# A change to a kernel

A Trainium2 kernel in raw Bass. Each change is traced through the code before it is run; then its result is given, and at the end why.

## The inputs

From the reference program:

~~~python
kernel_name = 'mk_early_fusion_d1_tok_img768_r4_1a9aac'
~~~

The reference program's inputs, by name, type and shape:

~~~text
x: float32 [2, 3, 64, 64]
txt: float32 [2, 128, 192]
L0_tok_W0: float32 [64, 48]
L0_tok_b0: float32 [64]
L0_tok_W1: float32 [64, 192]
L0_tok_b1: float32 [64]
L0_tok_W2: float32 [64, 768]
L0_tok_b2: float32 [64]
L0_tok_Wf: float32 [192, 192]
L0_tok_bf: float32 [192]
L0_tok_idx0: int32 [4096]
L0_tok_idx1: int32 [1024]
L0_tok_idx2: int32 [256]
L0_attn_w_qkv: float32 [192, 576]
L0_attn_b_qkv: float32 [576]
L0_attn_w_out: float32 [192, 192]
L0_attn_b_out: float32 [192]
L0_ffn_w_router: float32 [4, 192]
L0_ffn_gamma1: float32 [192]
L0_ffn_beta1: float32 [192]
L0_ffn_w1: float32 [1344, 192]
L0_ffn_b1: float32 [1344]
L0_ffn_w2: float32 [384, 960]
L0_ffn_b2: float32 [384]
~~~

## The kernel

This version passes the check below. Parts that the changes do not touch are left out, as marked.

~~~python
from contextlib import ExitStack
import numpy as np
import concourse.bass as bass
from concourse import mybir
F32 = mybir.dt.float32
F32R = mybir.dt.float32r
BF16 = mybir.dt.bfloat16
U32 = mybir.dt.uint32
ALU = mybir.AluOpType
ACT = mybir.ActivationFunctionType
AX_X = mybir.AxisListType.X
P = 128
B = 2
IMG = 64
CH = 3
GP = 16
EMBED = 64
D = 192
# ... lines 19 to 21 left out
SEQ = IMG_TOK + TXT_TOK
TOK = B * SEQ
NT = TOK // P
TB = SEQ // P
H = 12
HD = D // H
SLOT = 64
PAIRS = H // 2
HEADS = B * H
GROUP = 4
GROUPS = HEADS // GROUP
STEPS = HEADS // 2
AHEAD = 4
LAST = STEPS + 1
PROBS = 8
VS = 32
RING = 3
# ... lines 39 to 44 stand in the diff
CAP = SEQ // 2
ORDER = (2, 5, 0, 3, 1, 4)
BLOCKS = [0, 24, 48, 96, 192]
KC = MT + 2
SMALL = 512 + E * P + D + 1
def constants():
    def interp(n_in):
        pos = np.clip((np.arange(IMG_TOK) + 0.5) * (n_in / IMG_TOK) - 0.5, 0, n_in - 1)
        i0 = np.floor(pos).astype(int)
        i1 = np.minimum(i0 + 1, n_in - 1)
# ... lines 55 to 68 left out
    at = 512 + E * P
# ... lines 70 to 96 left out
def output_due(step):
    return (step - 3) // 2 if step % 2 == 1 and 3 <= step <= STEPS + 1 else None
def turn_order():
    order = [("in", t) for t in range(NT)] + [("A0", t) for t in range(TB)]
# ... lines 101 to 107 stand in the diff
    use_at = [{u: n for n, u in enumerate(uses[layer])} for layer in range(2)]
    turn_at = {u: n for n, u in enumerate(turn_order())}
    with ExitStack() as ctx:
        def sb(name, shape, dt=F32):
            return ctx.enter_context(nc.sbuf_tensor(name, shape, dt))
        def sem(name):
            return ctx.enter_context(nc.semaphore(name))
        psum = ctx.enter_context(nc.psum_tensor("psum", [P, 8, 512], F32))
        wide_sb = sb("wide_sb", [P, P + 512 + 16])
        small_sb = sb("small_sb", [P, SMALL])
        eye = wide_sb[:, 0:P]
        interp1 = wide_sb[:, P:P + 512]
        interp2 = small_sb[0:32, 0:512]
        eye_bf = sb("eye_bf", [P, P], BF16)
        pick_col = sb("pick_col", [P, 15], BF16)
        spread = sb("spread", [3 * E, E, P], BF16)
        masks = sb("masks", [E, D + 1], BF16)
# ... lines 125 to 136 stand in the diff
        wout_b = sb("wout_b", [D2 + 1, D])
        wr_a = sb("wr_a", [P, E])
        wr_b = sb("wr_b", [D2, E])
# ... lines 140 to 142 left out
        fc1_b = sb("fc1_b", [D2 + 1, MLP])
        fc2_sb = sb("fc2_sb", [P, KC, D])
        gelu = sb("gelu", [P, MT, TOK])
# ... lines 146 to 153 stand in the diff
        turned2 = sb("turned2", [96, 8, B, 16])
        level1 = sb("level1", [P, EMBED])
        level2 = sb("level2", [32, EMBED])
        levels = gelu[0:EMBED, 0:2, :].rearrange("p c n -> p (c n)").rearrange("p (l n) -> p l n", l=3)
        fc2_b = gelu[:, 4:MT, :].rearrange("p c n -> p (c n)").rearrange("p (c d) -> p c d", c=KC)
        hid = sb("hid", [P, NT, D])
        xn = sb("xn", [P, NT, D])
        stats = sb("stats", [P, NT, 6])
        mv = sb("mv", [P, NT, 2])
        var_eps = sb("var_eps", [P, NT])
        rstd = sb("rstd", [P, NT])
        half = sb("half", [P, NT])
        x_a = sb("x_a", [P, TOK])
        x_b = sb("x_b", [D2 + 1, TOK])
        nat_q = sb("nat_q", [P, 2, H, SLOT])
        nat_k = sb("nat_k", [P, 2, H, SLOT])
        q_t = sb("q_t", [P, PAIRS, TOK], F32R)
        k_t = sb("k_t", [P, PAIRS, TOK], F32R)
        v_sb = sb("v_sb", [P, NT, H, VS])
# ... lines 173 to 204 left out
        in_tok = sem("in_tok")
# ... lines 206 to 210 left out
        got1 = sem("got1")
        got2 = sem("got2")
        got0 = [sem(f"got0_{part}") for part in range(2)]
# ... lines 214 to 219 stand in the diff
        dve_done = sem("dve_done")
        mv_ready = sem("mv_ready")
        rstd_ready = sem("rstd_ready")
        xn_ready = sem("xn_ready")
        y_ready = sem("y_ready")
        pe_turn = sem("pe_turn")
        turned = sem("turned")
        qkv_done = sem("qkv_done")
        high_ready = sem("high_ready")
        low_ready = sem("low_ready")
        stack_psum = sem("stack_psum")
        stack_ready = sem("stack_ready")
        stack_ready_v = sem("stack_ready_v")
# ... lines 233 to 258 left out
        hin_ready = sem("hin_ready")
# ... lines 260 to 266 left out
        fc2_done = sem("fc2_done")
        z_ready = sem("z_ready")
        stored = sem("stored")
# ... lines 270 to 275 stand in the diff
            sp.dma_start(ix2[:], idx2).then_inc(in_idx, 16)
            sp.dma_start(ix0[:], idx0).then_inc(in_idx, 16)
            for b in range(B):
                sp.dma_start(hid[:, TB * b + TB - 1, :], txt[b]).then_inc(in_txt, 16)
            sp.dma_start(wide_sb[:], wide).then_inc(in_wide, 16)
# ... lines 281 to 289 stand in the diff
            sp.dma_start(wr_b[:], wr[P:]).then_inc(in_out, 16)
            sp.dma_start(gb_a[:], gb[0:P]).then_inc(in_out, 16)
            sp.dma_start(gb_b[:], gb[P:]).then_inc(in_out, 16)
            sp.dma_start(fc1_a[:], fc1[0:P, 0:MLP]).then_inc(in_fc1, 16)
            sp.dma_start(fc1_b[:], fc1[P:, 0:MLP]).then_inc(in_fc1, 16)
            for half, dst in enumerate((fc2_sb, fc2_b)):
                cols = slice(half * D, (half + 1) * D)
                sp.dma_start(dst[:, 0:KC - 1, :], fc2[0:(KC - 1) * P, cols].rearrange("(c p) d -> p c d", p=P)).then_inc(in_fc2, 16)
                sp.dma_start(dst[0:D2 + 1, KC - 1, :], fc2[(KC - 1) * P:, cols]).then_inc(in_fc2, 16)
            sp.wait_ge(qkv_done, NT)
            sp.dma_start(wqkv_a[:], fc1[0:P, MLP:]).then_inc(in_qkv, 16)
            sp.dma_start(wqkv_b[:], fc1[P:, MLP:]).then_inc(in_qkv, 16)
            for layer in range(2):
                for g in range(GROUPS):
                    sp.wait_ge(rows_ready, layer * GROUPS + g + 1)
# ... lines 305 to 308 left out
            for t in range(NT):
                b, p = divmod(t, TB)
                sp.wait_ge(z_ready, t + 1)
                sp.dma_start(out[b, p * P:(p + 1) * P, :], z[:, t, :]).then_inc(stored, 16)
            sp.wait_ge(stored, 16 * NT)
        @block.gpsimd
        def _(pool):
            pool.wait_ge(in_idx, 48)
            def gather(dst, rows, index, done):
                nc.gpsimd.indirect_dma_start(
                    out=dst, out_offset=None, in_=rows,
                    in_offset=bass.IndirectOffsetOnAxis(ap=index, axis=0)).then_inc(done, 16)
            def root(n, tiles):
                pool.wait_ge(mv_ready, n + 1)
# ... lines 323 to 334 stand in the diff
                    pool.wait_ge(weight_ready, B)
                    for t in range(NT):
                        pool.wait_ge(mlp_copied, t + 1)
                        pool.tensor_tensor(mlp[:, t, :], mlp[:, t, :], weight_d[:, t, :], ALU.mult).then_inc(mlp_weighted, 1)
                        pool.wait_ge(mlp_weighted, t + 1)
                        pool.tensor_tensor(acc[:, t, :], acc[:, t, :], mlp[:, t, :], ALU.add).then_inc(mlp_added, 1)
                if layer == 0:
                    root(3, slice(0, TB))
                    root(4, slice(0, TB))
                if layer == 0:
                    root(5, slice(TB, NT))
                    root(6, slice(TB, NT))
        @block.tensor
        def _(pe):
            mm = nc.tensor.matmul
            def coarse_levels():
# ... lines 351 to 356 stand in the diff
                last.then_inc(pe_tok, 1)
                pe.wait_ge(apart, 2)
                for b in range(B):
                    last = nc.tensor.transpose(psum[0:96, 1, b * P:(b + 1) * P], own2[:, b].rearrange("p j c -> p (j c)"), eye)
                last.then_inc(pe_tok, 1)
                pe.wait_ge(ev_tok, 1)
                for jh in range(2):
                    last = mm(psum[:, 2, 0:EMBED], turned1[:, jh].rearrange("p b g -> p (b g)"), w1_sb[:, jh, :],
                              start=jh == 0, stop=jh == 1)
                last.then_inc(pe_tok, 1)
                pe.wait_ge(ev_tok, 2)
                for jh in range(8):
                    last = mm(psum[0:32, 3, 0:EMBED], turned2[:, jh].rearrange("p b g -> p (b g)"), w2_sb[:, jh, :],
                              start=jh == 0, stop=jh == 7)
                last.then_inc(pe_tok, 1)
                pe.wait_ge(ev_tok, 3)
# ... lines 373 to 448 stand in the diff
                            if f == 0:
# ... lines 450 to 458 stand in the diff
                pe.wait_ge(gelu_ready, B * MT)
                for c in range(MT):
                    last = mm(psum[:, bank, 0:D], gelu[:, c, t * P:(t + 1) * P], fc2_sb[:, c, :],
                              start=c == 0, stop=c == MT - 1)
                last.then_inc(mlp_done, 1)
            def turn_next(src, kind, t):
                n = turn_at[kind, t]
                if kind == "X":
                    pe.wait_ge(xn_ready, NT + t + 1)
                if kind == "Y":
                    pe.wait_ge(y_ready, t + 1)
                if n - 3 >= turn_at["A0", 0]:
                    pe.wait_ge(turned, n - 2)
                turn(src, t, 3 + n % 3, pe_turn)
            def logits(b):
                for t in range(b * TB, (b + 1) * TB):
                    pe.wait_ge(turned, turn_at["X", t] + 1)
                    tok = slice(t * P, (t + 1) * P)
# ... lines 477 to 509 left out
            def feed_forward_up(b, f):
                n = b * MT + f
                pe.wait_ge(hin_ready, b + 1)
                if n >= 2:
                    pe.wait_ge(gelu_ready, n - 1)
                tok = slice(b * SEQ, (b + 1) * SEQ)
# ... lines 516 to 518 left out
            def attention(layer):
                def free_ring_bank(use):
# ... lines 521 to 528 left out
                    elif before[0] == "T":
                        pe.wait_ge(turned, turn_at[f"A{layer}", before[1]] + 1)
# ... lines 531 to 535 left out
                        pe.wait_ge(rows_ready, layer * GROUPS + before[1] + 1)
                def scores_for_max(pair, qt):
                    b, p = divmod(pair, PAIRS)
# ... lines 539 to 546 stand in the diff
                def turn_maxima(g):
                    free_ring_bank(("M", g))
                    pe.wait_ge(max_ready, tile_count(layer, 2 * g + 1, TB - 1, 1))
                    for qt in range(TB):
                        last = nc.tensor.transpose(psum[0:GROUP, bank_of[layer]["M", g], qt * P:(qt + 1) * P],
                                                   neg_max[:, g % 3, qt, :], eye)
                    last.then_inc(rows_psum, 1)
                def scores_for_exp(pair, kt):
                    b, p = divmod(pair, PAIRS)
                    if pair % 2 == 0 and kt == 0:
                        pe.wait_ge(rows_in[layer][pair // 2], 16 * GROUP // 2)
# ... lines 558 to 581 left out
                def project_output(t, bank):
                    w_a, w_b, done = ((wout_a[:], wout_b[:], proj_done),
                                      (fc2_sb[:, MT, :], fc2_sb[0:D2 + 1, MT + 1, :], fc2_done))[layer]
                    tok = slice(t * P, (t + 1) * P)
                    pe.wait_ge(turned, turn_at[f"A{layer}", t] + 1)
                    mm(psum[:, bank, 0:D], att_a[:, tok], w_a, start=True, stop=False)
                    mm(psum[:, bank, 0:D], att_b[:, tok], w_b, start=False, stop=True).then_inc(done, 1)
                pe.wait_ge(stack_ready, 2 * NT * (layer + 1))
                pe.wait_ge(stack_ready_v, NT * (layer + 1))
                for step in range(-AHEAD, LAST + 1):
# ... lines 592 to 608 left out
                    if 0 <= t < TB:
                        free_ring_bank(("T", t))
                        pe.wait_ge(norm_ready, layer * GROUPS + GROUPS // B)
# ... lines 612 to 616 left out
                if layer == 0:
                    for t in range(TB):
                        turn_next(xn, "X", t)
# ... lines 620 to 624 left out
                for t in range(TB, NT):
                    if t + 1 < NT:
                        turn_next(att, f"A{layer}", t + 1)
                    if t >= TB + 2:
                        pe.wait_ge((hid_ready, z_ready)[layer], t - 1)
# ... lines 630 to 641 stand in the diff
            pe.wait_ge(hid_ready, NT)
            spread_gates(0)
            for n in range(E * TB):
                count(0, n)
            for t in range(TB, NT):
                turn_next(xn, "X", t)
            logits(1)
            pe.wait_ge(gate_all_ready, E)
            for n in range(8):
                keep_clock(0)
# ... lines 652 to 656 left out
            pe.wait_ge(turned, turn_at["Y", NT - 1] + 1)
            for f in range(MT):
# ... lines 659 to 661 left out
                if f == 1:
                    spread_gates(1)
                if f >= MT - E:
# ... lines 665 to 688 stand in the diff
                act.wait_ge(pe_turn, turn_at[kind, t] + 1)
                act.activation(dst_a[:, tok], psum[:, bank, 0:P], ACT.Copy)
                act.activation(dst_b[0:D2, tok], psum[0:D2, bank, P:2 * P], ACT.Copy).then_inc(turned, 1)
            def copy_expert_input(t):
                tok = slice(t * P, (t + 1) * P)
                n = turn_at["Y", t]
                act.wait_ge(pe_turn, n + 1)
                act.activation(x_a[:, tok], psum[:, 3 + n % 3, 0:P], ACT.Identity, scale=gb_a[:, 0:1], bias=gb_a[:, 1:2])
                act.activation(x_b[0:D2, tok], psum[0:D2, 3 + n % 3, P:2 * P], ACT.Identity,
                               scale=gb_b[:, 0:1], bias=gb_b[:, 1:2]).then_inc(turned, 1)
# ... lines 699 to 702 left out
            def copy_gate_rows(b):
                act.wait_ge(parts_psum, b + 1)
                act.activation(gate_rows[:, b * TB:(b + 1) * TB],
                               psum[0:3 * E, 7, 0:TB * P // 2].bitcast(BF16).rearrange("p (t b) -> p t b", b=P),
                               ACT.Copy).then_inc(gate_rows_ready, 1)
            def copy_gate_all(b):
                for e in range(E):
                    act.wait_ge(spread_done, b * E + e + 1)
                    act.activation(gate_all[:, b, e, :], psum[:, e % 2, 0:SEQ], ACT.Copy).then_inc(gate_all_ready, 1)
# ... lines 712 to 715 left out
            def stacks(layer, t):
                tile = ORDER[t] if layer == 0 else t
                for u in (0, 2):
                    n = 3 * (layer * NT + t) + u
                    act.wait_ge(stack_psum, n + 1)
# ... lines 721 to 749 stand in the diff
                        if 0 <= step < STEPS:
                            for a in range(2):
                                n = tile_count(layer, step, i, a) - 1
# ... lines 753 to 756 left out
                                act.activation(prob[:, head % PROBS, i, :], psum[:, 3 + n % 4, 0:SEQ], ACT.Exp,
                                               scale=float(HD) ** -0.5).then_inc(exp_ready, 1)
                        if i == 0 and maxima_due(step) is not None:
# ... lines 760 to 765 left out
                            act.activation(max_row[:, g % 2, :], psum[0:GROUP, bank_of[layer]["M", g], 0:SEQ],
                                           ACT.Copy).then_inc(rows_ready, 1)
                        if i == 0 and output_due(step) is not None:
                            g = output_due(step)
                            act.wait_ge(av_done, layer * GROUPS + g + 1)
                            act.activation(out_t[:, g % 2, :], psum[0:GROUP * VS, 7, 0:SEQ], ACT.Copy).then_inc(out_t_ready, 1)
                    if layer == 1 and 0 <= step + AHEAD < NT:
                        t = step + AHEAD
                        act.wait_ge(mlp_done, t + 1)
                        act.activation(mlp[:, t, :], psum[:, bank_of[layer]["F", t], 0:D], ACT.Copy).then_inc(mlp_copied, 1)
                    t = step - TURN_STEP
                    if 0 <= t < TB:
                        copy_turned(f"A{layer}", t, bank_of[layer]["T", t], att_a, att_b)
                if layer == 0:
                    for t in range(TB):
                        copy_turned("X", t, 3 + turn_at["X", t] % 3, xf_a, xf_b)
                    for t in range(TB):
                        copy_expert_input(t)
                    exp_logits(0)
# ... lines 785 to 796 stand in the diff
            for t in range(TB, NT):
                copy_turned("X", t, 3 + turn_at["X", t] % 3, xf_a, xf_b)
            for t in range(TB, NT):
                copy_expert_input(t)
            exp_logits(1)
            for f in range(MT):
                gelus(0, f)
                if f == 0:
# ... lines 805 to 811 stand in the diff
            chain = [0]
            def link(instruction):
                chain[0] += 1
                instruction.then_inc(dve_done, 1)
                dve.wait_ge(dve_done, chain[0])
            dve.memset(half[:], -0.5)
            def add_halves():
                dve.wait_ge(in_fc2, 64)
# ... lines 820 to 845 stand in the diff
                    dve.tensor_scalar(dst[:, t, :], src[:, t, :], mv[:, t, 0:1], rstd[:, t:t + 1],
                                      ALU.subtract, ALU.mult).then_inc(ready, 1)
            def add_residual(t, bank):
                dve.wait_ge(proj_done, t + 1)
                dve.tensor_tensor(hid[:, t, :], psum[:, bank, 0:D], hid[:, t, :], ALU.add).then_inc(hid_ready, 1)
            def second_norm(b):
                tiles = range(b * TB, (b + 1) * TB)
                normalised(3 + 2 * b, hid, xn, xn_ready, tiles)
                dve.wait_ge(xn_ready, NT + (b + 1) * TB)
                dve.tensor_tensor(acc[:, b * TB:(b + 1) * TB], hid[:, b * TB:(b + 1) * TB], xn[:, b * TB:(b + 1) * TB], ALU.add)
                moments(xn, 1e-6, tiles)
            def form_output(t, bank):
                dve.wait_ge(fc2_done, t + 1)
                link(dve.tensor_tensor(z[:, t, :], psum[:, bank, 0:D], weight_d[:, t, :], ALU.mult))
                dve.tensor_tensor(z[:, t, :], z[:, t, :], acc[:, t, :], ALU.add).then_inc(z_ready, 1)
            def middle_stack(layer, t):
                tile = ORDER[t] if layer == 0 else t
                n = 3 * (layer * NT + t) + 1
                dve.wait_ge(stack_psum, n + 1)
                for dst, pair, i in ((q_t, 4, 0), (k_t, 0, 2)):
# ... lines 866 to 880 stand in the diff
            def attention(layer):
                def normalise(g):
                    b, h0 = divmod(g * GROUP, H)
# ... lines 884 to 886 left out
                    o = psum[:, bank_of[layer]["O", g], 0:TB * P].rearrange("p (q h d) -> p q h d", q=TB, h=GROUP)
                    link(dve.reciprocal(den[:, g % 2], o[:, :, :, HD]))
                    dst = att[:, TB * b:TB * (b + 1), h0 * HD:(h0 + GROUP) * HD].rearrange("p q (h d) -> p q h d", h=GROUP)
                    dve.tensor_tensor(dst, o[:, :, :, 0:HD],
                                      den[:, g % 2].rearrange("p q (h o) -> p q h o", o=1).to_broadcast([P, TB, GROUP, HD]),
                                      ALU.mult).then_inc(norm_ready, 1)
                for step in range(-AHEAD, LAST + 1):
                    pair = step + AHEAD
                    for i in range(TB):
                        if pair < STEPS:
                            g, half_of = divmod(pair, 2)
                            for a in range(2):
                                dve.wait_ge(s1_done, tile_count(layer, pair, i, a))
# ... lines 900 to 922 left out
            dve.memset(nat_k[:], 1.0).then_inc(consts_ready, 1)
            dve.memset(v_sb[:, 0:TB], 0.0)
            normalised(0, hid, xn, xn_ready, range(2, NT, TB))
            dve.memset(v_sb[:, TB:NT], 0.0).then_inc(v_zeroed, 1)
# ... lines 927 to 929 left out
            dve.wait_ge(in_tok, 112)
# ... lines 931 to 936 left out
            dve.tensor_copy(own1[:], gat1[:].rearrange("p j (b c) -> p b j c", b=B)).then_inc(apart, 1)
            dve.wait_ge(got2, 2 * 16)
            dve.tensor_copy(own2[:], gat2[:].rearrange("p j (b c) -> p b j c", b=B)).then_inc(apart, 1)
            dve.wait_ge(pe_tok, 1)
            dve.tensor_copy(turned1[:], psum[0:96, 0, 0:B * P].rearrange("p (b j g) -> p j b g", b=B, j=2)).then_inc(ev_tok, 1)
            dve.wait_ge(pe_tok, 2)
            dve.tensor_copy(turned2[:], psum[0:96, 1, 0:B * P].rearrange("p (b j g) -> p j b g", b=B, j=8)).then_inc(ev_tok, 1)
            dve.wait_ge(pe_tok, 3)
            dve.tensor_copy(level1[:], psum[:, 2, 0:EMBED]).then_inc(ev_tok, 1)
# ... lines 946 to 954 stand in the diff
                tiles = slice(b * TB, (b + 1) * TB)
                g, total = gate[:, tiles], gsum[:, tiles]
                wide_of = lambda one: one.rearrange("p (t o) -> p t o", o=1).to_broadcast([P, TB, E])
                dve.wait_ge(logits_done, b + 1)
                logits = psum[:, 6 + b, b * TB * E:(b + 1) * TB * E].rearrange("p (t e) -> p t e", e=E)
                link(dve.tensor_reduce(top[:, tiles], logits, AX_X, ALU.max))
                dve.tensor_tensor(g, logits, wide_of(top[:, tiles]), ALU.subtract).then_inc(logits_in, 1)
                dve.wait_ge(exp4_ready, b + 1)
                link(dve.tensor_reduce(total, g, AX_X, ALU.add))
                link(dve.reciprocal(total, total))
# ... lines 965 to 969 left out
                dve.tensor_copy(part[:, tiles, 2, :], rest[:, tiles, 1, :]).then_inc(parts_ready, 1)
# ... lines 971 to 991 left out
            def expert_input(b, bank):
                tok = slice(b * SEQ, (b + 1) * SEQ)
                dve.wait_ge(turned, turn_at["Y", (b + 1) * TB - 1] + 1)
                dve.wait_ge(coef_psum, b + 1)
                dve.tensor_tensor(x_a[:, tok], x_a[:, tok], psum[:, bank, 0:SEQ], ALU.mult)
                dve.tensor_tensor(x_b[:, tok], x_b[:, tok], psum[0:D2 + 1, bank + 1, 0:SEQ], ALU.mult).then_inc(hin_ready, 1)
            def output_weights(b):
                tiles = slice(b * TB, (b + 1) * TB)
# ... lines 1000 to 1029 left out
def kernel(x, txt, L0_tok_W0, L0_tok_b0, L0_tok_W1, L0_tok_b1, L0_tok_W2, L0_tok_b2, L0_tok_Wf, L0_tok_bf,
# ... lines 1031 to 1034 left out
    a = {k: np.asarray(v) for k, v in locals().items() if k not in ("bacc", "run_bass_kernel_spmd")}
    x = a["x"]
    def patches(p):
        h = IMG // p
        t = x.reshape(B, CH, h, p, h, p).transpose(2, 4, 0, 3, 5, 1)
        return t.reshape(h * h, B * p * p * CH)
    def index(name, shape, order):
# ... lines 1042 to 1059 stand in the diff
        "wr": a["L0_ffn_w_router"].T,
        "gb": np.stack([a["L0_ffn_gamma1"], a["L0_ffn_beta1"]], axis=1),
        "fc1": bias(a["L0_ffn_w1"].T, a["L0_ffn_b1"]),
        "fc2": bias(a["L0_ffn_w2"].T, a["L0_ffn_b2"]),
        "wide": wide, "small": small,
    }
    arrays = {k: np.ascontiguousarray(v) for k, v in arrays.items()}
    nc = bacc.Bacc("TRN2", target_bir_lowering=False, num_devices=1)
    args = [nc.dram_tensor(k, v.shape, mybir.dt.from_np(v.dtype), kind="ExternalInput").ap() for k, v in arrays.items()]
    out = nc.dram_tensor("out", (B, SEQ, D), F32, kind="ExternalOutput").ap()
# ... lines 1070 to 1072 left out
~~~

## The check

Each version is built for the chip and then run in the instruction-level simulator with its race detector on. The run must end, and the outputs must be finite and agree with the reference within bounds. A version can fail by a data race, a semaphore race, a deadlock, NaN or inf, wrong values, a read of memory that it has not written, or a refusal by the build. The simulator fills memory that was never written with NaN and refuses most reads of bytes that still belong to an earlier tile.

## Change 1, to the kernel above

~~~diff
--- before.py
+++ after.py
@@ -39,6 +39,7 @@
 TURN_STEP = STEPS // 2 + 2
 LN2_STEP = STEPS
 LN3_STEP = STEPS + 1
+ROOT_FIRST = 28
 MLP = 4 * D
 MT = MLP // P
 E = 4
@@ -101,7 +102,7 @@
     order += [("X", t) for t in range(TB)] + [("Y", t) for t in range(TB)] + [("A0", t) for t in range(TB, NT)]
     order += [("X", t) for t in range(TB, NT)] + [("Y", t) for t in range(TB, NT)]
     return order + [("A1", t) for t in range(NT)]
-def early_fusion(nc, rows0, rows1, rows2, idx0, idx1, idx2, w0, w1, w2, tok_bias, wf, bf, txt,
+def early_fusion(nc, rows0, rows1, rows2, idx0, idx1, idx2, w0, w1, w2, b0, tok_bias, wf, txt,
                  wqkv, wout, wr, gb, fc1, fc2, wide, small, out):
     uses = [ring_uses(layer) for layer in range(2)]
     bank_of = [{u: n % RING for n, u in enumerate(uses[layer])} for layer in range(2)]
@@ -125,12 +126,13 @@
         ix0 = sb("ix0", [P, 32], U32)
         ix1 = sb("ix1", [P, 8], U32)
         ix2 = sb("ix2", [P, 2], U32)
-        w0_sb = sb("w0_sb", [48, EMBED])
+        w0_sb = sb("w0_sb", [EMBED, B, 96])
+        w0f = sb("w0f", [96, B, D])
+        b0_sb = sb("b0_sb", [EMBED + 1, P])
         w1_sb = sb("w1_sb", [96, 2, EMBED])
         w2_sb = sb("w2_sb", [96, 8, EMBED])
         tok_bias_sb = sb("tok_bias_sb", [EMBED, 3])
-        wf_sb = sb("wf_sb", [EMBED, 3, D])
-        bf_sb = sb("bf_sb", [P, D])
+        wf_sb = sb("wf_sb", [EMBED + 1, 3, D])
         wqkv_a = sb("wqkv_a", [P, 3 * D])
         wqkv_b = sb("wqkv_b", [D2 + 1, 3 * D])
         wout_a = sb("wout_a", [P, D])
@@ -146,8 +148,7 @@
         gat0 = sb("gat0", [P, 32, 6])
         gat1 = sb("gat1", [P, 8, 24])
         gat2 = sb("gat2", [P, 2, 96])
-        turned0 = sb("turned0", [48, B, 2, P])
-        own0 = sb("own0", [P, 2, B, GP, CH])
+        turned0 = sb("turned0", [96, 2, P])
         own1 = sb("own1", [P, B, 8, 12])
         own2 = sb("own2", [P, B, 2, 48])
         turned1 = sb("turned1", [96, 2, B, 64])
@@ -214,6 +215,12 @@
         consts_ready = sem("consts_ready")
         v_zeroed = sem("v_zeroed")
         apart = sem("apart")
+        folded = sem("folded")
+        image_turned = sem("image_turned")
+        image_done = sem("image_done")
+        image_copied = sem("image_copied")
+        v_done = sem("v_done")
+        v_copied = sem("v_copied")
         pe_tok = sem("pe_tok")
         ev_tok = sem("ev_tok")
         ev_level = sem("ev_level")
@@ -270,6 +277,8 @@
         block = ctx.enter_context(nc.Block())
         def tile_count(layer, pair, i, a):
             return (layer * STEPS + pair) * 2 * TB + 2 * i + a + 1
+        def v_bank(layer, t):
+            return 2 + layer * (t % 2)
         @block.sync
         def _(sp):
             sp.dma_start(ix1[:], idx1).then_inc(in_idx, 16)
@@ -281,9 +290,8 @@
             sp.dma_start(wqkv_a[:], wqkv[0:P]).then_inc(in_qkv, 16)
             sp.dma_start(wqkv_b[:], wqkv[P:]).then_inc(in_qkv, 16)
             for dst, src in ((small_sb, small), (w1_sb, w1), (w2_sb, w2), (w0_sb, w0),
-                             (tok_bias_sb, tok_bias), (wf_sb, wf)):
+                             (tok_bias_sb, tok_bias), (wf_sb, wf), (b0_sb, b0)):
                 sp.dma_start(dst[:], src).then_inc(in_tok, 16)
-            sp.dma_start(bf_sb[:], bf[0:1, :].to_broadcast([P, D])).then_inc(in_tok, 16)
             sp.dma_start(wout_a[:], wout[0:P]).then_inc(in_out, 16)
             sp.dma_start(wout_b[:], wout[P:]).then_inc(in_out, 16)
             sp.dma_start(wr_a[:], wr[0:P]).then_inc(in_out, 16)
@@ -323,12 +331,14 @@
                 pool.tensor_tensor(rstd[:, tiles], var_eps[:, tiles], half[:, tiles], ALU.pow).then_inc(rstd_ready, 1)
             for j in range(8):
                 gather(gat1[:, j, :], rows1, ix1[:, j:j + 1], got1)
-            root(0, slice(2, NT, TB))
+                if j == 1:
+                    root(0, slice(2, NT, TB))
             for j in range(2):
                 gather(gat2[:, j, :], rows2, ix2[:, j:j + 1], got2)
             for j in range(32):
                 gather(gat0[:, j, :], rows0, ix0[:, j:j + 1], got0[j // GP])
-            root(1, slice(0, NT, TB))
+                if j == ROOT_FIRST:
+                    root(1, slice(0, NT, TB))
             root(2, slice(1, NT, TB))
             for layer in range(2):
                 if layer == 1:
@@ -351,6 +361,9 @@
                 for done, n in ((high_ready, 4), (low_ready, 2), (stack_ready, 4), (stack_ready_v, 2)):
                     pe.wait_ge(done, n)
                 pe.wait_ge(in_tok, 112)
+                for b in range(B):
+                    last = mm(psum[0:96, 6, b * D:(b + 1) * D], w0_sb[:, b, :], wf_sb[0:EMBED, 0, :], start=True, stop=True)
+                last.then_inc(folded, 1)
                 pe.wait_ge(apart, 1)
                 for b in range(B):
                     last = nc.tensor.transpose(psum[0:96, 0, b * P:(b + 1) * P], own1[:, b].rearrange("p j c -> p (j c)"), eye)
@@ -373,76 +386,99 @@
                 mm(psum[0:EMBED, 4, :], level1[:], interp1, start=True, stop=True).then_inc(pe_tok, 1)
                 pe.wait_ge(ev_tok, 4)
                 mm(psum[0:EMBED, 5, :], level2[:], interp2, start=True, stop=True).then_inc(pe_tok, 1)
-            def image_part(gt):
-                done = 2 * (gt + 1)
-                pe.wait_ge(apart, 3 + gt)
-                pe.wait_ge(stack_ready_v, done)
-                for b in range(B):
-                    last = nc.tensor.transpose(psum[0:48, 6, b * P:(b + 1) * P],
-                                               own0[:, gt, b].rearrange("p j c -> p (j c)"), eye)
-                last.then_inc(pe_tok, 1)
-                pe.wait_ge(ev_level, 3 + 2 * gt)
-                pe.wait_ge(stack_ready, 2 * done)
-                mm(psum[0:EMBED, 7, 0:B * P], w0_sb[:], turned0[:, :, gt, :], start=True, stop=True).then_inc(pe_tok, 1)
-                pe.wait_ge(ev_level, 4 + 2 * gt)
-                pe.wait_ge(high_ready, 2 * done)
-                pe.wait_ge(low_ready, done)
+                pe.wait_ge(ev_level, 2)
+            def image_base(gt):
+                if gt:
+                    pe.wait_ge(image_copied, gt)
+                mm(psum[:, 3, 0:B * D], b0_sb[:], wf_sb[:, 0:1, :].to_broadcast([EMBED + 1, B, D]), start=True, stop=False)
                 for b in range(B):
                     n = 2 * b + gt
-                    for lv in range(3):
-                        last = mm(psum[:, b, 0:D], levels[:, lv, n * P:(n + 1) * P], wf_sb[:, lv, :],
-                                  start=lv == 0, stop=lv == 2)
-                    last.then_inc(pe_tok, 1)
+                    at = psum[:, 3, b * D:(b + 1) * D]
+                    for lv in range(1, 3):
+                        mm(at, levels[:, lv - 1, n * P:(n + 1) * P], wf_sb[0:EMBED, lv, :], start=False, stop=False)
+            def turn_image(gt):
+                pe.wait_ge(got0[gt], GP * 16)
+                if gt:
+                    pe.wait_ge(turned, 2 + 2 * gt)
+                nc.tensor.transpose(psum[0:96, 4, 0:P], gat0[:, GP * gt:GP * (gt + 1), :].rearrange("p j c -> p (j c)"),
+                                    eye).then_inc(image_turned, 1)
+            def image_pixels(gt):
+                pe.wait_ge(ev_level, 3 + gt)
+                mm(psum[:, 3, 0:B * D], turned0[:, gt, :], w0f[:], start=False, stop=True).then_inc(image_done, 1)
             def turn(src, t, bank, done):
                 nc.tensor.transpose(psum[:, bank, 0:P], src[:, t, 0:P], eye)
                 nc.tensor.transpose(psum[0:D2, bank, P:2 * P], src[:, t, P:D], eye).then_inc(done, 1)
-            def project(layer, first, end):
-                wa, wb, at = wqkv_a, wqkv_b, 0
-                def stack_copied(n, u):
-                    if u == 1:
-                        pe.wait_ge(stack_ready_v, n + 1)
-                    else:
-                        pe.wait_ge(stack_ready, 2 * n + (u > 0) + 1)
-                def stacks(t):
-                    pe.wait_ge(high_ready, 2 * (layer * NT + t + 1))
-                    pe.wait_ge(low_ready, layer * NT + t + 1)
-                    for u in range(3):
-                        if layer * NT + t >= 1:
-                            stack_copied(layer * NT + t - 1, u)
-                        for i in range(4):
-                            c = 4 * u + i
-                            nat = (nat_q, nat_k)[c // PAIRS]
-                            pair = c % PAIRS
-                            last = nc.tensor.transpose(
-                                psum[:, 5 + u, i * P:(i + 1) * P],
-                                nat[:, t % 2, 2 * pair:2 * pair + 2, :], eye)
-                        last.then_inc(stack_psum, 1)
-                def turn_input(t):
-                    pe.wait_ge(xn_ready, t + 1)
-                    if t >= 1:
-                        pe.wait_ge(turned, t)
-                    turn(xn, ORDER[t], 4, pe_turn)
+            def stack_copied(n, u):
+                if u == 1:
+                    pe.wait_ge(stack_ready_v, n + 1)
+                else:
+                    pe.wait_ge(stack_ready, 2 * n + (u > 0) + 1)
+            def stacks(layer, t):
+                pe.wait_ge(high_ready, 2 * (layer * NT + t + 1))
+                pe.wait_ge(low_ready, layer * NT + t + 1)
+                for u in range(3):
+                    if layer * NT + t >= 1:
+                        stack_copied(layer * NT + t - 1, u)
+                    for i in range(4):
+                        c = 4 * u + i
+                        nat = (nat_q, nat_k)[c // PAIRS]
+                        pair = c % PAIRS
+                        last = nc.tensor.transpose(
+                            psum[:, 5 + u, i * P:(i + 1) * P],
+                            nat[:, t % 2, 2 * pair:2 * pair + 2, :], eye)
+                    last.then_inc(stack_psum, 1)
+            def turn_input(t):
+                pe.wait_ge(xn_ready, t + 1)
+                if t >= 1:
+                    pe.wait_ge(turned, t)
+                if t >= 4:
+                    pe.wait_ge(ev_level, 4)
+                turn(xn, ORDER[t], 4, pe_turn)
+            def project_tile(layer, t):
+                n = layer * NT + t
                 if layer == 0:
-                    turn_input(first)
-                for t in range(first, end):
-                    if layer == 0:
-                        if t + 1 < end:
-                            turn_input(t + 1)
-                        pe.wait_ge(turned, t + 1)
-                    else:
-                        pe.wait_ge(hin_ready, t // TB + 1)
-                    if t >= 2:
-                        pe.wait_ge(high_ready, 2 * (layer * NT + t - 1))
-                        pe.wait_ge(low_ready, layer * NT + t - 1)
-                    tile = ORDER[t] if layer == 0 else t
-                    tok = slice(tile * P, (tile + 1) * P)
-                    for bank, w in ((2 * (t % 2), slice(at, at + 2 * D)),
-                                    (2 * (t % 2) + 1, slice(at + 2 * D, at + 3 * D))):
-                        n = w.stop - w.start
-                        mm(psum[:, bank, 0:n], x_a[:, tok], wa[:, w], start=True, stop=False)
-                        last = mm(psum[:, bank, 0:n], x_b[:, tok], wb[:, w], start=False, stop=True)
-                    last.then_inc(qkv_done, 1)
-                    if layer == 1 and t == 1:
+                    pe.wait_ge(turned, t + 1)
+                else:
+                    pe.wait_ge(hin_ready, t // TB + 1)
+                tile = ORDER[t] if layer == 0 else t
+                tok = slice(tile * P, (tile + 1) * P)
+                if n >= 1:
+                    pe.wait_ge(v_copied, n - layer)
+                bank = v_bank(layer, t)
+                mm(psum[:, bank, 0:D], x_a[:, tok], wqkv_a[:, 2 * D:3 * D], start=True, stop=False)
+                mm(psum[:, bank, 0:D], x_b[:, tok], wqkv_b[:, 2 * D:3 * D], start=False, stop=True).then_inc(v_done, 1)
+                if t >= 2:
+                    pe.wait_ge(high_ready, 2 * (n - 1))
+                    pe.wait_ge(low_ready, n - 1)
+                mm(psum[:, t % 2, 0:2 * D], x_a[:, tok], wqkv_a[:, 0:2 * D], start=True, stop=False)
+                mm(psum[:, t % 2, 0:2 * D], x_b[:, tok], wqkv_b[:, 0:2 * D], start=False, stop=True).then_inc(qkv_done, 1)
+            def project_text():
+                turn_input(0)
+                turn_input(1)
+                project_tile(0, 0)
+                project_tile(0, 1)
+                stacks(0, 0)
+                stacks(0, 1)
+            def project_images():
+                turn_input(2)
+                turn_input(3)
+                project_tile(0, 2)
+                project_tile(0, 3)
+                image_base(1)
+                stacks(0, 2)
+                turn_image(1)
+                stacks(0, 3)
+                image_pixels(1)
+                turn_input(4)
+                turn_input(5)
+                project_tile(0, 4)
+                project_tile(0, 5)
+                stacks(0, 4)
+                stacks(0, 5)
+            def project_experts():
+                for t in range(NT):
+                    project_tile(1, t)
+                    if t == 1:
                         coefficients(1, 6)
                         for f in range(MT):
                             feed_forward_up(1, f)
@@ -450,9 +486,9 @@
                                 turn_chosen()
                         pe.wait_ge(weight_ready, B)
                         pe.wait_ge(gelu_ready, B * MT)
-                    if t > first:
-                        stacks(t - 1)
-                stacks(end - 1)
+                    if t >= 1:
+                        stacks(1, t - 1)
+                stacks(1, NT - 1)
             def keep_clock(bank):
                 mm(psum[:, bank, 0:256], eye, wide_sb[:, 0:256], start=True, stop=True)
             def feed_forward_down(t, bank):
@@ -539,8 +575,6 @@
                     for a in range(2):
                         rows = slice(SLOT * a, SLOT * a + 3 * HD)
                         free_ring_bank(("S", pair, qt, a))
-                        if qt == a == 0:
-                            keep_clock(bank_of[layer]["S", pair, qt, a])
                         mm(psum[:, bank_of[layer]["S", pair, qt, a], 0:SEQ],
                            q_t[rows, p, b * SEQ + qt * P:b * SEQ + (qt + 1) * P],
                            k_t[rows, p, b * SEQ:(b + 1) * SEQ], start=True, stop=True).then_inc(s1_done, 1)
@@ -630,12 +664,12 @@
                     project_output(t, t % 2)
             pe.wait_ge(in_qkv, 32)
             pe.wait_ge(in_wide, 16)
-            project(0, 0, 2)
+            project_text()
             coarse_levels()
-            image_part(0)
-            project(0, 2, 4)
-            image_part(1)
-            project(0, 4, 6)
+            image_base(0)
+            turn_image(0)
+            image_pixels(0)
+            project_images()
             pe.wait_ge(in_out, 96)
             attention(0)
             gates_to_rows(0)
@@ -665,24 +699,21 @@
                     for n in range(TB):
                         count(1, TB * (f - MT + E) + n)
             pe.wait_ge(in_qkv, 64)
-            project(1, 0, NT)
+            project_experts()
             attention(1)
         @block.scalar
         def _(act):
             def coarse_levels():
-                act.wait_ge(pe_tok, 5)
+                act.wait_ge(folded, 1)
+                act.activation(w0f[:], psum[0:96, 6, 0:B * D].rearrange("p (b d) -> p b d", b=B), ACT.Copy)
                 act.wait_ge(in_tok, 112)
-                act.activation(levels[:, 1, :], psum[0:EMBED, 4, :], ACT.Identity, bias=tok_bias_sb[:, 1:2]).then_inc(ev_level, 1)
-                act.wait_ge(pe_tok, 6)
-                act.activation(levels[:, 2, :], psum[0:EMBED, 5, :], ACT.Identity, bias=tok_bias_sb[:, 2:3]).then_inc(ev_level, 1)
-            def image_part(gt):
-                act.wait_ge(pe_tok, 7 + 4 * gt)
-                act.activation(turned0[:, :, gt, :], psum[0:48, 6, 0:B * P].rearrange("p (b n) -> p b n", b=B),
-                               ACT.Copy).then_inc(ev_level, 1)
-                act.wait_ge(pe_tok, 8 + 4 * gt)
-                act.activation(levels[:, 0, :].rearrange("p (b g n) -> p b g n", b=B, g=2)[:, :, gt, :],
-                               psum[0:EMBED, 7, 0:B * P].rearrange("p (b n) -> p b n", b=B),
-                               ACT.Identity, bias=tok_bias_sb[:, 0:1]).then_inc(ev_level, 1)
+                for lv in range(1, 3):
+                    act.wait_ge(pe_tok, 4 + lv)
+                    act.activation(levels[:, lv - 1, :], psum[0:EMBED, 3 + lv, :], ACT.Identity,
+                                   bias=tok_bias_sb[:, lv:lv + 1]).then_inc(ev_level, 1)
+            def turned_image(gt):
+                act.wait_ge(image_turned, gt + 1)
+                act.activation(turned0[:, gt, :], psum[0:96, 4, 0:P], ACT.Copy).then_inc(ev_level, 1)
             def copy_turned(kind, t, bank, dst_a, dst_b):
                 tile = ORDER[t] if kind == "in" else t
                 tok = slice(tile * P, (tile + 1) * P)
@@ -721,29 +752,51 @@
                     pair = 0 if u == 0 else 2
                     act.activation((q_t if u == 0 else k_t)[:, pair:pair + 4, tile * P:(tile + 1) * P],
                                    psum[:, 5 + u, :].rearrange("p (a b) -> p a b", b=P), ACT.Copy).then_inc(stack_ready, 1)
-            def project(layer, first, end):
-                if layer == 0:
-                    copy_turned("in", first, 4, x_a, x_b)
-                for t in range(first, end):
-                    if layer == 0 and t + 1 < end:
-                        copy_turned("in", t + 1, 4, x_a, x_b)
-                    act.wait_ge(qkv_done, layer * NT + t + 1)
-                    if t == 0:
-                        act.wait_ge(consts_ready, 1)
-                    if layer * NT + t >= 2:
-                        act.wait_ge(stack_psum, 3 * (layer * NT + t - 1))
-                    src = psum[:, 2 * (t % 2), 0:2 * D].rearrange("p (s h d) -> p s h d", s=2, h=H)
-                    for s, nat, slots in ((0, nat_q, (0, 2)), (1, nat_k, (0, 1))):
-                        dst = nat[:, t % 2].bitcast(F32R)
-                        for n, slot in enumerate(slots):
-                            last = act.activation(dst[:, :, slot * HD:(slot + 1) * HD], src[:, s], ACT.Copy)
-                        last.then_inc(high_ready, 1)
-                    if layer == 1 and t == 1:
+            def high_parts(layer, t):
+                n = layer * NT + t
+                act.wait_ge(qkv_done, n + 1)
+                if n == 0:
+                    act.wait_ge(consts_ready, 1)
+                if n >= 2:
+                    act.wait_ge(stack_psum, 3 * (n - 1))
+                src = psum[:, t % 2, 0:2 * D].rearrange("p (s h d) -> p s h d", s=2, h=H)
+                for s, nat, slots in ((0, nat_q, (0, 2)), (1, nat_k, (0, 1))):
+                    dst = nat[:, t % 2].bitcast(F32R)
+                    for slot in slots:
+                        last = act.activation(dst[:, :, slot * HD:(slot + 1) * HD], src[:, s], ACT.Copy)
+                    last.then_inc(high_ready, 1)
+            def copy_input(t):
+                copy_turned("in", t, 4, x_a, x_b)
+            def project_text():
+                copy_input(0)
+                copy_input(1)
+                high_parts(0, 0)
+                high_parts(0, 1)
+                stacks(0, 0)
+                stacks(0, 1)
+            def project_images():
+                copy_input(2)
+                copy_input(3)
+                high_parts(0, 2)
+                high_parts(0, 3)
+                stacks(0, 2)
+                turned_image(1)
+                stacks(0, 3)
+                copy_input(4)
+                copy_input(5)
+                high_parts(0, 4)
+                high_parts(0, 5)
+                stacks(0, 4)
+                stacks(0, 5)
+            def project_experts():
+                for t in range(NT):
+                    high_parts(1, t)
+                    if t == 1:
                         for f in range(MT):
                             gelus(1, f)
-                    if t > first:
-                        stacks(layer, t - 1)
-                stacks(layer, end - 1)
+                    if t >= 1:
+                        stacks(1, t - 1)
+                stacks(1, NT - 1)
             def attention(layer):
                 for step in range(-AHEAD, LAST + 1):
                     for i in range(TB):
@@ -785,12 +838,10 @@
                 for t in range(TB, NT):
                     kind = f"A{layer}"
                     copy_turned(kind, t, 3 + turn_at[kind, t] % 3, att_a, att_b)
-            project(0, 0, 2)
+            project_text()
             coarse_levels()
-            image_part(0)
-            project(0, 2, 4)
-            image_part(1)
-            project(0, 4, 6)
+            turned_image(0)
+            project_images()
             attention(0)
             copy_gate_rows(0)
             copy_gate_all(0)
@@ -805,7 +856,7 @@
                     copy_gate_rows(1)
                 if f == 1:
                     copy_gate_all(1)
-            project(1, 0, NT)
+            project_experts()
             attention(1)
         @block.vector
         def _(dve):
@@ -820,26 +871,28 @@
                 dve.tensor_tensor(fc2_sb[:, 0:KC - 1, :], fc2_sb[:, 0:KC - 1, :], fc2_b[:, 0:KC - 1, :], ALU.add)
                 link(dve.tensor_tensor(fc2_sb[0:D2 + 1, KC - 1, :], fc2_sb[0:D2 + 1, KC - 1, :],
                                        fc2_b[0:D2 + 1, KC - 1, :], ALU.add))
-            def image_part(gt):
-                dve.wait_ge(got0[gt], GP * 16)
-                dve.tensor_copy(own0[:, gt], gat0[:, GP * gt:GP * (gt + 1), :].rearrange("p j (b c) -> p b j c", b=B))\
-                   .then_inc(apart, 1)
+            def image_norm(gt):
+                tiles = range(gt, NT, TB)
+                dve.wait_ge(image_done, gt + 1)
                 for b in range(B):
-                    dve.wait_ge(pe_tok, 9 + 4 * gt + b)
-                    last = dve.tensor_tensor(hid[:, TB * b + gt, :], psum[:, b, 0:D], bf_sb[:], ALU.add)
+                    last = dve.bn_stats(stats[:, TB * b + gt, :], psum[:, 3, b * D:(b + 1) * D])
                 link(last)
-                moments(hid, 1e-5, range(gt, NT, TB))
-                normalised(1 + gt, hid, xn, xn_ready, range(gt, NT, TB))
-            def moments(src, eps, tiles):
-                for t in tiles:
-                    last = dve.bn_stats(stats[:, t, :], src[:, t, :])
-                link(last)
+                settle(1e-5, tiles)
+                dve.tensor_copy(hid[:, gt:NT:TB, :], psum[:, 3, 0:B * D].rearrange("p (b d) -> p b d", b=B)).then_inc(image_copied, 1)
+                dve.wait_ge(image_copied, gt + 1)
+                normalised(1 + gt, hid, xn, xn_ready, tiles)
+            def settle(eps, tiles):
                 for t in tiles:
                     last = dve.bn_aggr(mv[:, t, :], stats[:, t, :])
                 link(last)
                 span = slice(tiles[0], tiles[-1] + 1, tiles[1] - tiles[0])
                 dve.tensor_scalar(var_eps[:, span], mv[:, span, 1], eps, None,
                                   ALU.add).then_inc(mv_ready, 1)
+            def moments(src, eps, tiles):
+                for t in tiles:
+                    last = dve.bn_stats(stats[:, t, :], src[:, t, :])
+                link(last)
+                settle(eps, tiles)
             def normalised(n, src, dst, ready, tiles):
                 dve.wait_ge(rstd_ready, n + 1)
                 for t in tiles:
@@ -866,15 +919,19 @@
                     last = dve.tensor_copy(dst[:, pair:pair + 2, tile * P:(tile + 1) * P],
                                            psum[:, 6, i * P:(i + 2) * P].rearrange("p (a b) -> p a b", b=P))
                 last.then_inc(stack_ready_v, 1)
+            def low_parts(layer, t):
+                n = layer * NT + t
+                dve.wait_ge(v_done, n + 1)
+                v = psum[:, v_bank(layer, t), 0:D].rearrange("p (h d) -> p h d", d=HD)
+                dve.tensor_copy(v_sb[:, ORDER[t] if layer == 0 else t, :, 0:HD], v).then_inc(v_copied, 1)
+                dve.wait_ge(high_ready, 2 * (n + 1))
+                bank = psum[:, t % 2, 0:2 * D].rearrange("p (s h d) -> p s h d", s=2, h=H)
+                dve.tensor_tensor(nat_q[:, t % 2, :, HD:2 * HD].bitcast(F32R), bank[:, 0], nat_q[:, t % 2, :, 0:HD], ALU.subtract)
+                dve.tensor_tensor(nat_k[:, t % 2, :, 2 * HD:3 * HD].bitcast(F32R), bank[:, 1], nat_k[:, t % 2, :, 0:HD],
+                                  ALU.subtract).then_inc(low_ready, 1)
             def project(layer, first, end):
                 for t in range(first, end):
-                    dve.wait_ge(high_ready, 2 * (layer * NT + t + 1))
-                    bank = psum[:, 2 * (t % 2), 0:2 * D].rearrange("p (s h d) -> p s h d", s=2, h=H)
-                    dve.tensor_tensor(nat_q[:, t % 2, :, HD:2 * HD].bitcast(F32R), bank[:, 0], nat_q[:, t % 2, :, 0:HD], ALU.subtract)
-                    dve.tensor_tensor(nat_k[:, t % 2, :, 2 * HD:3 * HD].bitcast(F32R), bank[:, 1], nat_k[:, t % 2, :, 0:HD], ALU.subtract)
-                    v = psum[:, 2 * (t % 2) + 1, 0:D].rearrange("p (h d) -> p h d", d=HD)
-                    last = dve.tensor_copy(v_sb[:, ORDER[t] if layer == 0 else t, :, 0:HD], v)
-                    last.then_inc(low_ready, 1)
+                    low_parts(layer, t)
                     if t > first:
                         middle_stack(layer, t - 1)
                 middle_stack(layer, end - 1)
@@ -946,9 +1003,9 @@
             dve.wait_ge(pe_tok, 4)
             dve.tensor_copy(level2[:], psum[0:32, 3, 0:EMBED]).then_inc(ev_tok, 1)
             add_halves()
-            image_part(0)
+            image_norm(0)
             project(0, 2, 4)
-            image_part(1)
+            image_norm(1)
             project(0, 4, 6)
             attention(0)
             def softmax(b):
@@ -1042,18 +1099,25 @@
         i = a[name].view(np.uint32)
         return i.reshape(shape).transpose(order)
     wide, small = constants()
+    w0 = np.zeros((EMBED, B, GP, B, CH), np.float32)
+    for b in range(B):
+        w0[:, b, :, b, :] = a["L0_tok_W0"].reshape(EMBED, GP, CH)
+    w0 = w0.reshape(EMBED, B, 96)
+    wf = np.zeros((EMBED + 1, 3, D), np.float32)
+    wf[:EMBED] = a["L0_tok_Wf"].T.reshape(3, EMBED, D).transpose(1, 0, 2)
+    wf[EMBED, 0] = a["L0_tok_bf"]
     bias = lambda w, b: np.concatenate([w, b[None, :]], axis=0)
     arrays = {
         "rows0": patches(1), "rows1": patches(2), "rows2": patches(4),
         "idx0": index("L0_tok_idx0", (2, P, GP), (1, 0, 2)).reshape(P, 32),
         "idx1": index("L0_tok_idx1", (64, 2, 8), (1, 0, 2)).reshape(P, 8),
         "idx2": index("L0_tok_idx2", (16, 8, 2), (1, 0, 2)).reshape(P, 2),
-        "w0": a["L0_tok_W0"].T,
+        "w0": w0,
         "w1": a["L0_tok_W1"].T.reshape(2, 96, EMBED).transpose(1, 0, 2),
         "w2": a["L0_tok_W2"].T.reshape(8, 96, EMBED).transpose(1, 0, 2),
+        "b0": np.concatenate([np.repeat(a["L0_tok_b0"][:, None], P, axis=1), np.ones((1, P), np.float32)]),
         "tok_bias": np.stack([a["L0_tok_b0"], a["L0_tok_b1"], a["L0_tok_b2"]], axis=1),
-        "wf": a["L0_tok_Wf"].T.reshape(3, EMBED, D).transpose(1, 0, 2),
-        "bf": a["L0_tok_bf"][None, :],
+        "wf": wf,
         "txt": a["txt"],
         "wqkv": bias(a["L0_attn_w_qkv"], a["L0_attn_b_qkv"]),
         "wout": bias(a["L0_attn_w_out"], a["L0_attn_b_out"]),
~~~

### Trace

1. The diff, hunk by hunk:
- `ROOT_FIRST = 28`. The signature swaps `bf` for `b0`, placed after `w2`.
- Buffers: `w0_sb` [64,2,96], new `w0f` [96,2,192], new `b0_sb` [65,128], `wf_sb` [65,3,192], `turned0` [96,2,128]; `bf_sb` and `own0` go.
- Six semaphores: `folded`, `image_turned`, `image_done`, `image_copied`, `v_done`, `v_copied`. `v_bank` is 2 in layer 0, and 2 or 3 in layer 1.
- Sync loads `b0` instead of `bf`. Pool moves `root(0)` after j = 1 and `root(1)` after j = 28.
- PE: fold into bank 6; image tiles accumulate in bank 3; image transposes in bank 4; V in `v_bank`, QK in bank t % 2; one `keep_clock` removed.
- ACT: `w0f` copy, `levels` slots 0 and 1, `turned_image`, `high_parts`.
- DVE: `image_norm`, `settle`, `low_parts`.
- Host: block-form `w0`, `b0`, extended `wf`.

2. Host data and space. The dict order w0, w1, w2, b0, tok_bias, wf, txt matches the signature. `in_tok` receives seven loads (small, w1, w2, w0, tok_bias, wf, b0), so 7·16 = 112, the value awaited. Per partition: +1536 (`w0f`) +512 (`b0_sb`) +512 (`w0_sb`) −768 (`bf_sb`) −768 (`own0`) −1024 (`turned0`) = 0 bytes.

3. Is the folded algebra right? `gat0` columns are (j, b, c), 16·6 = 96; `w0[:, b, :, b, :]` fills the same order and is zero for the other batch. The fold gives 96×192 per b, so `turned0[:, gt, :]` against `w0f[:]` gives 384 columns, batch-separated. `b0_sb` holds b0 in rows 0..63 and ones in row 64, and `wf[64, 0]` is bf: the base is b0·Wf0 + bf. `levels[:, lv - 1]` holds level lv in both writer and reader. The sum equals the old one, up to rounding.

4. Do the start flags survive in bank 3? The base matmul has `start=True` over all 384 columns; four level matmuls and the pixel matmul have `start=False`. The Trainium skill's PSUM page says a starting matmul clears the whole bank's bits. Between `image_base(1)` and `image_pixels(1)`, PE writes only 5, 6, 7 (stacks) and 4 (`turn_image`), so nothing clears bank 3. In the fold, bank 6 sees two starts on disjoint columns, each a single matmul, so clearing the first one's bits loses no data.

5. Bank 6 hand-off. The fold follows `stack_ready_v` ≥ 2, so the text middle stacks are read. ACT copies `w0f` before its two level copies; PE waits `ev_level` ≥ 2 before leaving `coarse_levels`. That covers the next bank 6 write in `stacks(0, 2)`. `image_pixels(0)` reads `w0f` after `ev_level` ≥ 3, later still on ACT.

6. Bank 4. `turn_image(0)` follows `ev_level` 2, so interp1 is read out. `turn_input(2)` follows `image_pixels(0)`, which waited `ev_level` 3. `turn_image(1)` waits `turned` ≥ 4, meaning inputs 0..3 are copied. `turn_input(4)` waits `turned` 4 and `ev_level` 4. Every reuse has its wait.

7. Bank 3 against its readers. `level2` is copied by DVE before `ev_tok` 4, awaited on PE. `image_base(1)` waits `image_copied` ≥ 1, set by the `hid` copy after both `bn_stats`. After gt = 1, `turn_input(4)` needs `xn_ready` 5, which DVE gives only after `image_copied` 2; attention writes bank 3 later than that.

8. V banks. Layer 0, n = 1: `v_copied` ≥ 1, bank 2 free. n = 5: ≥ 5. Layer 1, t = 0: n = 6, ≥ 5; t = 2: n = 8, ≥ 7, so tile 6's copy from bank 2 is done; t = 5: ≥ 10 covers tile 9 in bank 3. Coarse level 1 in bank 2 comes after `low_ready` 2, which DVE raises after the second V copy; `ev_tok` 3 then frees bank 2 for tile 2.
Does layer 1 meet a former user of bank 2 earlier? The old code wrote banks 0, 1 at t = 0 and 2, 3 at t = 1 with no further effective wait between, so PE had no more protection there. The expert up-projection's bank lines are left out; banks 0 to 3 hold the same live set at that point.

9. QK banks 0 and 1. From t = 2, `high_ready` ≥ 2(n−1) and `low_ready` ≥ n−1 show tile n−2 read by both engines. DVE reads the bank only after `high_ready` 2(n+1), so it never overlaps ACT. The coarse transposes in 0 and 1 are read before `ev_tok` 1 and 2. `nat` reuse: ACT waits `stack_psum` 3(n−1), all transposes of tile n−2.

10. V write into `v_sb`: the removed order was `high_ready` before the copy. Now `v_done` n+1 precedes it. In layer 1 that increment sits on a PE matmul after attention(0)'s reads, and matmuls complete in order per the TensorE page. The `wqkv` reload on `qkv_done` NT is safe likewise, since the V matmul is issued before the QK pair.

11. Deadlock? Text: PE `project_tile(0, 1)` needs `v_copied` 1; DVE copies V before waiting for `high_ready`. Images: PE `stacks(0, 2)` needs high 6 and low 3, both from earlier ACT and DVE work. `turn_image(1)` is followed by `stacks(0, 3)`, which needs tile 2's stack copies; ACT runs `stacks(0, 2)` before `turned_image(1)`. `image_pixels(1)` then gets `ev_level` 4. DVE's `middle_stack` 3 is served by `stacks(0, 3)` before `image_done` 2.

12. Pool. `root(1)` at j = 28 waits `mv_ready` 2; that needs `got0[0]` (j ≤ 15), `got1` and `got2`, all issued. Gathers 29..31 follow, completing `got0[1]` for gt = 1; `root(2)` comes afterwards. `root(0)` at j = 1 needs the text moments; the printed `normalised(0, ...)` stands before the waits on gathers, while the moments line is left out. The cycle does not form.

13. DVE chain and operands. `bn_stats` reads one PSUM input, legal for VectorE. Stats and aggregate are each linked; the `hid` copy is awaited through `image_copied` before `normalised`. `mv_ready` still rises once per call, `xn_ready` twice. Broadcast moving data with step 0 is a later free dimension. Removing `keep_clock` drops no wait, since `free_ring_bank` stays.

14. Weighing: no fault found. The riskiest access is the long accumulation in bank 3 across other PE work, closed by `pe.wait_ge(image_copied, gt)` and by the other writes staying in banks 4 to 7. The remaining doubt is the unprinted bank lines of the expert phase. The forecast is a pass.

Verdict before the run: it passes the check (chance of passing: 85 in 100).

### Result

The version passed the check. It also gave the right result on a Trainium2 chip.

## Why change 1 passed

A near version failed with a data race:

~~~text
PsumBankConflict: PSUM bank conflict (core 0): Activation READ(psum) and the earlier DVE READ(psum) both use PSUM bank 3, partitions 0-31, and nothing orders them: the earlier instruction is DVE instruction #39 and engine Activation is only synchronized with DVE instructions through #35.
Prior Instruction I-2662 : DVE BNStats out=[dt.float32@stats_set+18:[[36, 128], [1, 6]]] in=[dt.float32@psum_set+1728:[[4096, 128], [1, 192]]]  update:S[dve_done]++1
Current Instruction I-1962 : ACT Activation wait:S[image_done]>=1 out=[dt.float32@hid_set:[[1152, 128], [1, 192]]] in=[dt.float32@psum_set+1536:[[4096, 128], [1, 192]], 0, 1, 0] func=ActivationFunctionType.Copy  update:S[image_copied]++1
~~~

From that version to this one (the hunks that bear on the fault; 3 others are left out):

~~~diff
--- before.py
+++ after.py
@@ -388,6 +390,5 @@
             def image_base(gt):
                 if gt:
-                    pe.wait_ge(image_copied, B * gt)
-                    pe.wait_ge(xn_ready, 2 + B * gt)
+                    pe.wait_ge(image_copied, gt)
                 mm(psum[:, 3, 0:B * D], b0_sb[:], wf_sb[:, 0:1, :].to_broadcast([EMBED + 1, B, D]), start=True, stop=False)
                 for b in range(B):
@@ -713,8 +715,4 @@
                 act.wait_ge(image_turned, gt + 1)
                 act.activation(turned0[:, gt, :], psum[0:96, 4, 0:P], ACT.Copy).then_inc(ev_level, 1)
-            def keep_image(gt):
-                act.wait_ge(image_done, gt + 1)
-                for b in range(B):
-                    act.activation(hid[:, TB * b + gt, :], psum[:, 3, b * D:(b + 1) * D], ACT.Copy).then_inc(image_copied, 1)
             def copy_turned(kind, t, bank, dst_a, dst_b):
                 tile = ORDER[t] if kind == "in" else t
@@ -785,5 +783,4 @@
                 turned_image(1)
                 stacks(0, 3)
-                keep_image(1)
                 copy_input(4)
                 copy_input(5)
@@ -845,5 +842,4 @@
             coarse_levels()
             turned_image(0)
-            keep_image(0)
             project_images()
             attention(0)
@@ -883,9 +879,7 @@
                 link(last)
                 settle(1e-5, tiles)
-                dve.wait_ge(rstd_ready, gt + 2)
-                for b in range(B):
-                    t = TB * b + gt
-                    dve.tensor_scalar(xn[:, t, :], psum[:, 3, b * D:(b + 1) * D], mv[:, t, 0:1], rstd[:, t:t + 1],
-                                      ALU.subtract, ALU.mult).then_inc(xn_ready, 1)
+                dve.tensor_copy(hid[:, gt:NT:TB, :], psum[:, 3, 0:B * D].rearrange("p (b d) -> p b d", b=B)).then_inc(image_copied, 1)
+                dve.wait_ge(image_copied, gt + 1)
+                normalised(1 + gt, hid, xn, xn_ready, tiles)
             def settle(eps, tiles):
                 for t in tiles:
~~~

After `image_done`, bank 3 holds both batches' image rows. They are needed twice: for the statistics and for `hid`. The risk is giving those two reads to different engines.

Here both stay on DVE. `dve.bn_stats(stats[:, TB * b + gt, :], psum[:, 3, b * D:(b + 1) * D])` is followed by `dve.tensor_copy(hid[:, gt:NT:TB, :], psum[:, 3, 0:B * D]...)`, and `normalised` then reads `hid`, not PSUM. PE restarts the bank only after `pe.wait_ge(image_copied, gt)`, whose increment sits on that copy.

The near version copied `hid` on ACT in `keep_image`, gated only by `act.wait_ge(image_done, gt + 1)`, the same event that starts DVE. The message names the pair. DVE BNStats reads psum+1728 (1536 + 192, the second batch) into stats+18 (tile 3, so `gt` = 0). The ACT Copy reads psum+1536 and waits only `image_done` >= 1. Both offsets lie in bank 3 (3 · 512 = 1536), on disjoint columns.

The rule comes from the message and agrees with the Trainium skill's PSUM page: two engines on one bank and quadrant must be ordered, reads against reads included. The page says such reads raise an error and mostly return wrong data; the near version on a chip is not run.

The trace in hindsight. The forecast was right. Step 7 decided it: `image_copied` is "set by the hid copy after both `bn_stats`", and that increment frees bank 3. It does not say that all reads of the bank now sit on one engine, which is what the near version broke; step 14 names accumulation as the risk instead. 

Step 8 leaves one thing open: the layer 1 wait of 5 does not cover the sixth V copy. `pe.wait_ge(low_ready, layer * NT + t + 1)` in `stacks(0, 5)` asks for 6 and covers it. Step 8 on the expert banks and step 12 on the text moments rested on left-out lines; the result settles both doubts for this version.

To carry over. When a PSUM result is needed both for statistics and for a copy to SBUF, check whether two engines start reading its bank on the same semaphore: disjoint columns and read-only access do not excuse the missing order.
